# Moving the low-part state subtractions of the recurrence from VectorE to GpSimd, with a gate copy on ScalarE rescheduled

A Trainium2 kernel in raw Bass, reviewed for correctness before it was run.

## The reference

~~~python
import numpy as np
import jax
import jax.numpy as jnp
def _softmax(x, axis=-1):
    return jax.nn.softmax(x, axis=axis)
def _gelu(x):
    return jax.nn.gelu(x, approximate=True)
def _silu(x):
    return jax.nn.silu(x)
def _sigmoid(x):
    return jax.nn.sigmoid(x)
def _layernorm(x, axis=-1, eps=1e-05):
    m = jnp.mean(x, axis=axis, keepdims=True)
    v = jnp.var(x, axis=axis, keepdims=True)
    return (x - m) / jnp.sqrt(v + eps)
def _scatter_add(tgt, idx, src, axis=0):
    return tgt.at[idx].add(src)
def _segment_sum(src, seg, n):
    return jax.ops.segment_sum(src, seg, n)
kernel_name = 'mk_rec_standalone_d1_rec_r8_3430cf'
def setup_inputs(seed: int=0):
    np.random.seed(seed)
    _w = jnp.asarray
    def _rec_inputs():
        import jax
        import jax.numpy as jnp
        _rk = jax.random.key(seed)
        r_state = -0.000928989 + 1.00043 * jax.random.normal(jax.random.fold_in(_rk, 1), (1024, 256), jnp.float32)
        r_token = jax.random.randint(jax.random.fold_in(_rk, 2), (1024,), 49, 31986, jnp.int32)
        return (r_state, r_token)
    r_state, r_token = _rec_inputs()
    def _L0_rec_setup():
        import jax, jax.numpy as jnp
        import numpy as np
        VOCAB = 4000
        HIDDEN = 256
        NLAYERS = 6
        BATCH = 512
        key = jax.random.key(seed)
        k1, k2, k3, k4 = jax.random.split(key, 4)
        state = jax.random.normal(k1, (BATCH, HIDDEN), dtype=jnp.float32)
        token = jax.random.randint(k2, (BATCH,), 0, VOCAB, dtype=jnp.int32)
        ih = jax.random.normal(k3, (NLAYERS, VOCAB, HIDDEN), dtype=jnp.float32) * 0.02
        hh = jax.random.normal(k4, (NLAYERS, HIDDEN, HIDDEN), dtype=jnp.float32) * 0.02
        return {'state': state, 'token': token, 'ih': ih, 'hh': hh}
    _L0_rec_all = _L0_rec_setup()
    _L0_rec_in = {k: v for k, v in _L0_rec_all.items() if k in ('ih', 'hh')}
    del _L0_rec_all
    return {'r_state': r_state, 'r_token': r_token, 'L0_rec_ih': _L0_rec_in['ih'], 'L0_rec_hh': _L0_rec_in['hh']}
def reference(r_state, r_token, L0_rec_ih, L0_rec_hh):
    import jax
    import jax.numpy as jnp
    def _L0_rec_ref(state, token, ih, hh):
        import jax, jax.numpy as jnp
        import numpy as np
        VOCAB = 4000
        HIDDEN = 256
        NLAYERS = 6
        BATCH = 512
        n_layers = ih.shape[0]
        for i in range(n_layers):
            gate = ih[i][token]
            state = jnp.tanh(state + jnp.matmul(state, hh[i]) * gate)
        return state
    y = _L0_rec_ref(r_state, r_token, L0_rec_ih, L0_rec_hh)
    return y
_drawn_inputs = setup_inputs
def setup_inputs(seed=0):
    import zlib
    import numpy as np
    out = dict(_drawn_inputs(seed))
    spreads = {}
    factors = {'L0_rec_ih': 3.854, 'L0_rec_hh': 3.835}
    for name, (base, spread) in spreads.items():
        noise = np.random.default_rng([zlib.crc32(name.encode()), seed]).standard_normal(out[name].shape)
        drawn = base * np.exp(spread * noise) if base else spread * noise
        out[name] = jnp.asarray(drawn.astype(out[name].dtype))
    for name, factor in factors.items():
        out[name] = (out[name] * factor).astype(out[name].dtype)
    return out
~~~

## The kernel before

This version passed the check below.

~~~python
import concourse.bass as bass
from concourse import mybir
from contextlib import ExitStack
P = 128
BATCH = 1024
HIDDEN = 256
LAYERS = 6
VOCAB = 4000
KC = HIDDEN // P
QUARTERS = 4
QB = BATCH // QUARTERS
TILES = BATCH // P
TPQ = TILES // QUARTERS
PART_LAYERS = [2, 4]
PARTS = len(PART_LAYERS)
FIRST_LAYER = [0, 2]
STEPS = LAYERS * QUARTERS
LAST = STEPS - QUARTERS
GATE_BANKS = 4
WARM_UP = 18
TURN_ORDER = [0, 1, 4, 5, 2, 6, 3, 7] + list(range(2 * QUARTERS, STEPS))
TURN_OF = {s: k for k, s in enumerate(TURN_ORDER)}
START = [(0, []), (1, []), (2, [0]), (3, [1, 4, 5, 2, 6]), (4, [3, 7]), (5, []), (6, [8])]
POOL_LOW = [9, 11, 13, 15, 17, 19]
POOL_WEIGHTS = [2, 3, 4, 5]
def recurrent_cells(nc, state_t, token, gates_first, gates_rest, hh, out_t):
    f32, f32r = mybir.dt.float32, mybir.dt.float32r
    i32, u32 = mybir.dt.int32, mybir.dt.uint32
    ALU, ACT = mybir.AluOpType, mybir.ActivationFunctionType
    gate_rows = [gates_first, gates_rest]
    state_v = state_t.rearrange("(c p) (q b) -> q p c b", p=P, q=QUARTERS)
    out_v = out_t.rearrange("(c p) (q b) -> q p c b", p=P, q=QUARTERS)
    w_v = hh.rearrange("l (c p) n -> l p c n", p=P)
    with ExitStack() as ctx:
        def sb(name, shape, dt):
            return ctx.enter_context(nc.sbuf_tensor(name, shape, dt))
        def sem(name):
            return ctx.enter_context(nc.semaphore(name))
        tok = sb("tok", [P, TILES], i32)
        tok_c = sb("tok_c", [P, TILES], f32)
        wrap = sb("wrap", [P, TILES], f32)
        row_of = sb("row_of", [P, TILES], i32)
        gate = [sb(f"gate{h}", [P, TILES, PART_LAYERS[h] * HIDDEN], f32) for h in range(PARTS)]
        gate_t = sb("gate_t", [P, STEPS, KC, QB], f32)
        w = sb("w", [P, LAYERS, KC, HIDDEN], f32)
        wh = sb("wh", [P, LAYERS, KC, HIDDEN], f32r)
        wl = sb("wl", [P, LAYERS, KC, HIDDEN], f32r)
        s = sb("s", [P, QUARTERS, KC, QB], f32)
        sh = sb("sh", [P, QUARTERS, KC, QB], f32r)
        sl = sb("sl", [P, QUARTERS, KC, QB], f32r)
        pre = sb("pre", [P, QUARTERS, KC, QB], f32)
        ident = sb("ident", [P, P], f32)
        prod = [ctx.enter_context(nc.psum_tensor(f"prod{q}", [P, KC, QB], f32)) for q in range(QUARTERS)]
        turned = [ctx.enter_context(nc.psum_tensor(f"turned{b}", [P, KC, QB], f32)) for b in range(GATE_BANKS)]
        tok_in = sem("tok_in")
        state_in = [sem(f"state_in{q}") for q in range(QUARTERS)]
        w_in = [sem(f"w_in{l}") for l in range(LAYERS)]
        gate_in = [[sem(f"gate_in{h}_{t}") for t in range(TILES)] for h in range(PARTS)]
        ident_zero = sem("ident_zero")
        ident_ready = sem("ident_ready")
        index_step = sem("index_step")
        rows_ready = sem("rows_ready")
        wh_ready = sem("wh_ready")
        wl_dve = sem("wl_dve")
        wl_pool = sem("wl_pool")
        sh_ready = sem("sh_ready")
        sl_dve = sem("sl_dve")
        sl_pool = sem("sl_pool")
        s_ready = sem("s_ready")
        gate_turned = sem("gate_turned")
        gate_ready = sem("gate_ready")
        prod_ready = sem("prod_ready")
        gated = sem("gated")
        pre_ready = sem("pre_ready")
        out_done = sem("out_done")
        def wait_wl(eng, l):
            if l in POOL_WEIGHTS:
                eng.wait_ge(wl_pool, POOL_WEIGHTS.index(l) + 1)
            else:
                eng.wait_ge(wl_dve, sum(k not in POOL_WEIGHTS for k in range(l + 1)))
        def wait_sl(eng, n):
            made = n - QUARTERS
            if made in POOL_LOW:
                eng.wait_ge(sl_pool, POOL_LOW.index(made) + 1)
            else:
                eng.wait_ge(sl_dve, n + 1 - sum(k <= made for k in POOL_LOW))
        with nc.Block() as block:
            @block.sync
            def _(sp):
                sp.dma_start(tok[:, :], token).then_inc(tok_in, 16)
                sp.dma_start(s[:, 0], state_v[0]).then_inc(state_in[0], 16)
                sp.dma_start(w[:, 0], w_v[0]).then_inc(w_in[0], 16)
                for q in range(1, QUARTERS):
                    sp.dma_start(s[:, q], state_v[q]).then_inc(state_in[q], 16)
                sp.dma_start(w[:, 1], w_v[1]).then_inc(w_in[1], 16)
                for l in range(2, LAYERS):
                    sp.wait_ge(gate_in[0][min(TILES - 1, 2 * l)], 16)
                    sp.dma_start(w[:, l], w_v[l]).then_inc(w_in[l], 16)
                for q in range(QUARTERS):
                    sp.wait_ge(s_ready, LAST + q + 1)
                    sp.dma_start(out_v[q], s[:, q]).then_inc(out_done, 16)
                sp.wait_ge(out_done, 16 * QUARTERS)
            @block.gpsimd
            def _(pool):
                nc.gpsimd.memset(ident[:, :], 0.0).then_inc(ident_zero, 1)
                pool.wait_ge(ident_zero, 1)
                nc.gpsimd.affine_select(out=ident[:, :], in_=ident[:, :], compare_op=ALU.not_equal, fill=1.0,
                                        base=0, pattern=[[-1, P]], channel_multiplier=1).then_inc(ident_ready, 1)
                pool.wait_ge(rows_ready, 1)
                for h in range(PARTS):
                    for t in range(TILES):
                        nc.gpsimd.indirect_dma_start(
                            gate[h][:, t], None, gate_rows[h],
                            bass.IndirectOffsetOnAxis(row_of[:, t:t + 1].bitcast(u32), 0),
                        ).then_inc(gate_in[h][t], 16)
                def low_weights(l):
                    pool.wait_ge(w_in[l], 16)
                    pool.wait_ge(wh_ready, l + 1)
                    nc.gpsimd.tensor_tensor(wl[:, l], w[:, l], wh[:, l].bitcast(f32), ALU.subtract).then_inc(wl_pool, 1)
                for l in POOL_WEIGHTS[:2]:
                    low_weights(l)
                for n in POOL_LOW:
                    q = n % QUARTERS
                    pool.wait_ge(s_ready, n + 1)
                    nc.gpsimd.tensor_tensor(sl[:, q], s[:, q], sh[:, q].bitcast(f32), ALU.subtract).then_inc(sl_pool, 1)
                    if n % QUARTERS == 3 and n // QUARTERS + 2 in POOL_WEIGHTS:
                        low_weights(n // QUARTERS + 2)
            @block.scalar
            def _(act):
                def round_weights(l):
                    act.wait_ge(w_in[l], 16)
                    nc.scalar.copy(wh[:, l], w[:, l]).then_inc(wh_ready, 1)
                def round_input(q):
                    act.wait_ge(state_in[q], 16)
                    nc.scalar.copy(sh[:, q], s[:, q]).then_inc(sh_ready, 1)
                def keep_gates(n):
                    k = TURN_OF[n]
                    act.wait_ge(gate_turned, k + 1)
                    nc.scalar.copy(gate_t[:, n], turned[k % GATE_BANKS][:, :, :]).then_inc(gate_ready, 1)
                def tanh(n):
                    q = n % QUARTERS
                    act.wait_ge(pre_ready, n + 1)
                    if n < LAST:
                        nc.scalar.activation(sh[:, q], pre[:, q], ACT.Tanh).then_inc(sh_ready, 1)
                    nc.scalar.activation(s[:, q], pre[:, q], ACT.Tanh).then_inc(s_ready, 1)
                round_input(0)
                round_weights(0)
                for q in range(1, QUARTERS):
                    round_input(q)
                round_weights(1)
                for n, kept in enumerate([[0, 1], [4, 5, 2], [6, 3], [7, 8]]):
                    for k in kept:
                        keep_gates(k)
                    tanh(n)
                    if n == 2:
                        round_weights(2)
                for n in range(QUARTERS, STEPS):
                    tanh(n)
                    if 8 < n + 3 < STEPS:
                        keep_gates(n + 3)
                    if n % QUARTERS == 2 and n // QUARTERS + 2 < LAYERS:
                        round_weights(n // QUARTERS + 2)
            @block.vector
            def _(dve):
                dve.wait_ge(tok_in, 16)
                nc.vector.tensor_scalar(tok_c[:, :], tok[:, :], -float(VOCAB), float(VOCAB - 1), ALU.max, ALU.min).then_inc(index_step, 1)
                dve.wait_ge(index_step, 1)
                nc.vector.tensor_scalar(wrap[:, :], tok_c[:, :], 0.0, float(VOCAB), ALU.is_lt, ALU.mult).then_inc(index_step, 1)
                dve.wait_ge(index_step, 2)
                nc.vector.tensor_tensor(row_of[:, :], tok_c[:, :], wrap[:, :], ALU.add).then_inc(rows_ready, 1)
                def low_weights(l):
                    dve.wait_ge(w_in[l], 16)
                    dve.wait_ge(wh_ready, l + 1)
                    nc.vector.tensor_tensor(wl[:, l], w[:, l], wh[:, l].bitcast(f32), ALU.subtract).then_inc(wl_dve, 1)
                def low_state(q):
                    nc.vector.tensor_tensor(sl[:, q], s[:, q], sh[:, q].bitcast(f32), ALU.subtract).then_inc(sl_dve, 1)
                def low_input(q):
                    dve.wait_ge(state_in[q], 16)
                    dve.wait_ge(sh_ready, q + 1)
                    low_state(q)
                low_input(0)
                low_weights(0)
                for q in range(1, QUARTERS):
                    low_input(q)
                low_weights(1)
                for n in range(STEPS):
                    q = n % QUARTERS
                    dve.wait_ge(prod_ready, n + 1)
                    dve.wait_ge(gate_ready, TURN_OF[n] + 1)
                    nc.vector.tensor_tensor(pre[:, q], prod[q][:, :, :], gate_t[:, n], ALU.mult).then_inc(gated, 1)
                    dve.wait_ge(gated, n + 1)
                    nc.vector.tensor_tensor(pre[:, q], pre[:, q], s[:, q], ALU.add).then_inc(pre_ready, 1)
                    if 0 <= n - 1 < LAST and n - 1 not in POOL_LOW:
                        dve.wait_ge(s_ready, n)
                        low_state((n - 1) % QUARTERS)
                    if n % QUARTERS == 3 and n // QUARTERS + 2 < LAYERS and n // QUARTERS + 2 not in POOL_WEIGHTS:
                        low_weights(n // QUARTERS + 2)
            @block.tensor
            def _(pe):
                def turn(k):
                    n = TURN_ORDER[k]
                    l, q = divmod(n, QUARTERS)
                    h = 0 if l < FIRST_LAYER[1] else 1
                    if k >= GATE_BANKS:
                        pe.wait_ge(gate_ready, k - GATE_BANKS + 1)
                    for t in range(TPQ):
                        tile = q * TPQ + t
                        pe.wait_ge(gate_in[h][tile], 16)
                        for c in range(KC):
                            at = (l - FIRST_LAYER[h]) * HIDDEN + c * P
                            last = nc.tensor.transpose(turned[k % GATE_BANKS][:, c, t * P:(t + 1) * P],
                                                       gate[h][:, tile, at:at + P], ident[:, :])
                    last.then_inc(gate_turned, 1)
                def product(n):
                    l, q = divmod(n, QUARTERS)
                    pe.wait_ge(wh_ready, l + 1)
                    pe.wait_ge(sh_ready, n + 1)
                    for m in range(KC):
                        passes = [(wh, sh), (wl, sh), (wh, sl)]
                        for i, (a, b) in enumerate(passes):
                            if m == 0 and i == 1:
                                wait_wl(pe, l)
                            if m == 0 and i == 2:
                                wait_sl(pe, n)
                            for c in range(KC):
                                last = nc.tensor.matmul(prod[q][:, m, :], a[:, l, c, m * P:(m + 1) * P], b[:, q, c, :],
                                                        start=(i == 0 and c == 0), stop=(i == 2 and c == KC - 1))
                    last.then_inc(prod_ready, 1)
                pe.wait_ge(ident_ready, 1)
                for _ in range(WARM_UP):
                    nc.tensor.transpose(turned[0][:, 0, 0:P], ident[:, :], ident[:, :])
                for n, turns in START:
                    product(n)
                    for k in turns:
                        turn(TURN_OF[k])
                for n in range(len(START), STEPS):
                    product(n)
                    if n + 2 < STEPS:
                        turn(n + 2)
def kernel(r_state, r_token, L0_rec_ih, L0_rec_hh):
    import numpy as _np
    import concourse.bacc as _bacc
    from concourse import mybir as _mybir
    from concourse.bass_utils import run_bass_kernel_spmd as _run
    ih = _np.asarray(L0_rec_ih).transpose(1, 0, 2)
    arrays = {
        "state_t": _np.ascontiguousarray(_np.asarray(r_state).T),
        "token": _np.ascontiguousarray(_np.asarray(r_token).reshape(TILES, P).T),
        "gates_first": _np.ascontiguousarray(ih[:, :FIRST_LAYER[1]]).reshape(VOCAB, -1),
        "gates_rest": _np.ascontiguousarray(ih[:, FIRST_LAYER[1]:]).reshape(VOCAB, -1),
        "hh": _np.ascontiguousarray(_np.asarray(L0_rec_hh)),
    }
    nc = _bacc.Bacc("TRN2", target_bir_lowering=False, num_devices=1)
    args = [nc.dram_tensor(f"{n}_dram", a.shape, _mybir.dt.from_np(a.dtype), kind="ExternalInput").ap() for n, a in arrays.items()]
    args.append(nc.dram_tensor("out_t_dram", (HIDDEN, BATCH), _mybir.dt.float32, kind="ExternalOutput").ap())
    recurrent_cells(nc, *args)
    r = _run(nc, [{f"{n}_dram": a for n, a in arrays.items()}], core_ids=[0])
    return _np.ascontiguousarray(r.results[0]["out_t_dram"].T)
~~~

## The change

The kernel runs six recurrent layers on four batch quarters. Each fp32 matmul is split into three f32r passes, over the rounded values and their low remainders. This change gives every low-state subtraction from step 4 to step 19 to GpSimd through `POOL_LOW`, so VectorE keeps the gating product, the residual add and the first few remainders. It also lets ScalarE run `tanh(3)` before it evacuates gate block 8, so that copy no longer delays the fourth quarter.

~~~diff
--- before.py
+++ after.py
@@ -20,9 +20,9 @@
 WARM_UP = 18
 TURN_ORDER = [0, 1, 4, 5, 2, 6, 3, 7] + list(range(2 * QUARTERS, STEPS))
 TURN_OF = {s: k for k, s in enumerate(TURN_ORDER)}
 START = [(0, []), (1, []), (2, [0]), (3, [1, 4, 5, 2, 6]), (4, [3, 7]), (5, []), (6, [8])]
-POOL_LOW = [9, 11, 13, 15, 17, 19]
+POOL_LOW = list(range(4, LAST))
 POOL_WEIGHTS = [2, 3, 4, 5]
 def recurrent_cells(nc, state_t, token, gates_first, gates_rest, hh, out_t):
     f32, f32r = mybir.dt.float32, mybir.dt.float32r
     i32, u32 = mybir.dt.int32, mybir.dt.uint32
@@ -147,14 +147,15 @@
                 round_weights(0)
                 for q in range(1, QUARTERS):
                     round_input(q)
                 round_weights(1)
-                for n, kept in enumerate([[0, 1], [4, 5, 2], [6, 3], [7, 8]]):
+                for n, kept in enumerate([[0, 1], [4, 5, 2], [6, 3], [7]]):
                     for k in kept:
                         keep_gates(k)
                     tanh(n)
                     if n == 2:
                         round_weights(2)
+                keep_gates(8)
                 for n in range(QUARTERS, STEPS):
                     tanh(n)
                     if 8 < n + 3 < STEPS:
                         keep_gates(n + 3)
~~~

## The check

The check is the build for the chip, then a run in the instruction-level simulator with its race detector on. The run must end, and the outputs must be finite and agree with the reference within bounds. The ways it can end:

A. it passes
B. a data race: two accesses to the same memory (SBUF, PSUM or DRAM) that nothing orders, a PSUM bank conflict among them
C. a semaphore race: a wait that different increments can meet, or an increment or clear that is not ordered with a wait and can change what the wait sees
D. deadlock or hang: instructions wait on each other for ever, whether the build finds the cycle, the simulator stops, or the run times out
E. NaN or inf turns up in an output or on the way
F. wrong values: finite, but they differ from the reference by more than the check allows
G. a read of memory that was never written or still holds another tile's data, or an access out of bounds
H. the build refuses the kernel: no space, an operand or instruction that the hardware rules do not allow, or a check of the builder such as low-precision accumulation
I. the chip stops the program with an error

## The review, before the run

`STEPS` is 24 and `LAST` is 20, so `POOL_LOW` goes from six odd steps to 4..19, sixteen entries.

**`sl` counts: safe.** `wait_sl` for products 0..7 uses `sl_dve >= n + 1`. VectorE makes four input remainders and then steps 0..3, eight increments in all. Products 8..23 wait for `sl_pool >= made - 3`, that is 1..16, and GpSimd makes sixteen.

**`sl`, `s`, `sh` reuse: safe.** GpSimd's first write of `sl[:, 0]` waits for `s_ready >= 5`. That implies `tanh(4)`, `pre_ready` 5 and `prod_ready` 5, so product 4 has read the old value and VectorE's write is ordered. ScalarE overwrites `sh` and `s` of a quarter only after the next product there, which itself waited for GpSimd's subtraction.

**`keep_gates(8)`: safe.** The order of copies is still 0, 1, 4, 5, 2, 6, 3, 7, 8, so `TURN_OF` still matches `gate_ready`. `turn(8)` follows product 6 and waits for `gate_ready >= 5`, already reached. It does not need `tanh(4)`, so ScalarE cannot block itself. The copy lands before VectorE's step 8 needs it.

**Deadlock: none found.** GpSimd's early `low_weights(3)` needs `wh_ready` 4, which follows `tanh(6)` and `keep_gates(9)`. Those need product 7 and `turn(9)`, which use only VectorE remainders. Then `sl` of step 4 releases product 8.

**`wl` and `wl_pool`: not safe.** GpSimd first runs `for l in POOL_WEIGHTS[:2]: low_weights(l)`, which makes layers 2 and 3 and brings `wl_pool` to 2. Inside the step loop stands `if n % QUARTERS == 3 and n // QUARTERS + 2 in POOL_WEIGHTS`.

With the old list the condition met n = 11 (layer 4), 15 (layer 5) and 19 (layer 6, not in the list). The new list also contains n = 7, and 7 // 4 + 2 = 3 is in `POOL_WEIGHTS`. Layer 3 is therefore subtracted a second time. The increments become:

- 1: layer 2
- 2: layer 3
- 3: layer 3 again, after `sl` of step 7
- 4: layer 4, after step 11
- 5: layer 5, after step 15

`wait_wl` still waits for 2, 3 and 4 for layers 3, 4 and 5. Three pairs result:

- Product 12 reads `wl[:, 3]` after `wl_pool >= 2`, which the first write meets. The second write comes after `sl` of step 7. The last GpSimd result PE awaited is `sl_pool >= 4` in product 11, which is exactly that step. `wait_sl` for product 12 comes only after the `wl` pass of m = 0. Nothing orders the second write with that read.
- Product 16 waits for `wl_pool >= 3`, met by the repeat. PE has seen only `sl_pool >= 8` (step 11), and layer 4 is written after that. PE can read `wl[:, 4]` before it is written.
- Product 20 waits for 4, met by layer 4, while layer 5 may still be pending.

The two writes of `wl[:, 3]` also have no wait on `wl_pool` between them. The repeated bytes are identical, but that does not order the accesses.

**Timing.** A two-input GpSimd operation over 512 fp32 elements takes about 1.1 µs by the Trainium skill's "GPSIMD Engine Reference" (about 2.6 cycles per element at 1.2 GHz). After `sl` of step 7, PE has eight matmuls of product 11 and two of product 12 before the `wl` read. If each 256-column f32r matmul takes about 0.1 µs, that is also near 1 µs, so a real overlap is plausible. An ordering check does not need the overlap. For layer 4 the same closeness could give an unwritten read, but only four steps later.

**Other points.** Index arithmetic, gathers, PSUM banks, the f32r splits and output stores are unchanged. The subtraction is the same operation on operands GpSimd already handled, and all are in SBUF. All `wl_pool` increments come from one in-order queue, so this is miscounting rather than a contest between incrementers.

The least trustworthy place is the `low_weights` call inside GpSimd's `for n in POOL_LOW` loop.

A 2%, B 86%, C 2%, D 1%, E 2%, F 2%, G 4%, H 0.5%, I 0.5%.

Forecast: B.

## The result

The version failed with a data race.

~~~text
RaceCondition: Single-core race (core 0)
WRITE(wl) without proper synchronization with prior op WRITE(wl) which is Pool instruction #25, but this WRITE is only synchronized with Pool instructions through #7.
Prior Instruction I-137 :  PL TensorTensor wait:S[wh_ready]>=4 out=[dt.float32r@wl_set+1536:[[3072, 128], [1, 512]]] in=[dt.float32@w_set+1536:[[3072, 128], [1, 512]], dt.float32@wh_set+1536:[[3072, 128], [1, 512]]] op=AluOpType.subtract  update:S[wl_pool]++1
Current Instruction I-148 :  PL TensorTensor wait:S[wh_ready]>=4 out=[dt.float32r@wl_set+1536:[[3072, 128], [1, 512]]] in=[dt.float32@w_set+1536:[[3072, 128], [1, 512]], dt.float32@wh_set+1536:[[3072, 128], [1, 512]]] op=AluOpType.subtract  update:S[wl_pool]++1
~~~

## The repair

A later version passed the same check. Against the failing version:

~~~diff
--- before.py
+++ after.py
@@ -21,7 +21,7 @@
 TURN_ORDER = [0, 1, 4, 5, 2, 6, 3, 7] + list(range(2 * QUARTERS, STEPS))
 TURN_OF = {s: k for k, s in enumerate(TURN_ORDER)}
 START = [(0, []), (1, []), (2, [0]), (3, [1, 4, 5, 2, 6]), (4, [3, 7]), (5, []), (6, [8])]
-POOL_LOW = list(range(4, LAST))
+POOL_LOW = list(range(8, LAST))
 POOL_WEIGHTS = [2, 3, 4, 5]
 def recurrent_cells(nc, state_t, token, gates_first, gates_rest, hh, out_t):
     f32, f32r = mybir.dt.float32, mybir.dt.float32r
~~~

## Why

The new list reaches a guard whose result depends on which steps are listed. In the GpSimd loop over `POOL_LOW`, `if n % QUARTERS == 3 and n // QUARTERS + 2 in POOL_WEIGHTS:` calls `low_weights`. With `[9, 11, 13, 15, 17, 19]`, the steps with remainder 3 were 11, 15 and 19. They gave layers 4, 5 and 6, and 6 is not in `POOL_WEIGHTS`. With `list(range(4, LAST))`, step 7 is also listed, and 7 // 4 + 2 = 3. Layer 3 had already been made by `for l in POOL_WEIGHTS[:2]:`, so GpSimd writes `wl[:, 3]` twice.

The tool message shows this pair. One row of `wl` holds 6 × 2 × 256 = 3072 elements and one layer holds 512, so `wl_set+1536` is layer 3. `S[wh_ready]>=4` is `l + 1` for that layer. The prior and current instructions have the same output, inputs and increment.

Nothing between the two writes tells GpSimd that the first has completed. GpSimd never waits on `wl_pool`. Its waits before the repeat reach `s_ready >= 8`, which leads back through `tanh(7)`, `pre_ready` and `prod_ready` to product 7. That product is in layer 1, whose weights are awaited through `wl_dve`. PE first waits on `wl_pool` in product 8, and for its second increment in product 12. No chain from the first write has returned to GpSimd by then. The checker did not accept order in GpSimd's queue as completion. The printed lines do not show how it arrives at `#7`.

The repeat also shifts every later `wl_pool` value. The increments become layers 2, 3, 3, 4, 5, while `wait_wl` still expects 2, 3, 4 and 5 at values 1 to 4. Product 16 can pass `wl_pool >= 3` on the repeat, before layer 4 is written. Product 20 can likewise pass `wl_pool >= 4` before layer 5 is written. The run stopped at the write pair, so these consequences were not run.

The repair is `POOL_LOW = list(range(8, LAST))`. Step 7 leaves the list, so the guard meets only 11, 15 and 19. Layer 3 is made once and `wl_pool` again counts 2, 3, 4, 5. This cures the fault, because both the second write and the shifted count are gone.

The `sl` bookkeeping follows the same list. VectorE takes steps 4 to 7 back and makes 4 + 8 = 12 increments for products 0 to 11. GpSimd makes 12 for products 12 to 23.

The `keep_gates(8)` change on ScalarE stays in the passing version and has nothing to do with the fault. Keeping the wider list and skipping layers already made before the loop would be another route, not run.

## On a chip

The reported pair itself should do no harm: both writes store the same bytes, and by the Trainium skill's "GPSIMD Engine Reference" each core handles its own partitions and starts an instruction after finishing its share of the previous one. The shifted count could do harm, since by the code PE may read `wl[:, 4]` or `wl[:, 5]` before it is written and multiply by whatever SBUF held. Whether timing would allow that on a chip was not run.

## The review in hindsight

The review forecast B and was right. The deciding step was to evaluate the guard for each listed step instead of only counting `sl` increments: "The new list also contains n = 7, and 7 // 4 + 2 = 3 is in `POOL_WEIGHTS`." It then listed the five `wl_pool` increments against the waits for 2, 3 and 4.

It also named the reported pair: "The two writes of `wl[:, 3]` also have no wait on `wl_pool` between them." This came after the read pairs and almost as an aside, although it is the first conflict in GpSimd's own order and needs no timing at all. It gave no transitive argument for that pair. Following `s_ready >= 8` back to product 7 in layer 1 would have shown that no `wl_pool` wait lies on the path.

The timing paragraph has a small flaw. Between products 11 and 12 PE also runs `turn(13)`, four transposes, which the count of ten matmuls leaves out. The verdict did not rest on it.

## What to carry to other kernels

When a list of steps is widened, evaluate every condition inside the loop over that list for each new entry, because work hung on the loop may fire again. An extra increment on a counting semaphore lets later waits whose thresholds leave it out pass one event early, so list the increments in order against the value each wait expects. Two GpSimd writes to the same bytes need a completion wait, a chain of waits or an explicit drain between them to pass this race detector, even when the bytes are identical.
